# A change to a kernel

A Trainium2 kernel in raw Bass. Each change is traced through the code before it is run; then its result is given, and at the end why.

## The inputs

The reference program's inputs, by name, type and shape:

~~~text
dense_ctx: float32 [512, 16]
ids: int32 [512, 39]
tbl_0: float32 [125000, 16]
tbl_1: float32 [125000, 16]
tbl_2: float32 [1250, 16]
tbl_3: float32 [1250, 16]
tbl_4: float32 [12500, 16]
tbl_5: float32 [1000, 16]
tbl_6: float32 [1250, 16]
tbl_7: float32 [125000, 16]
tbl_8: float32 [1000, 16]
tbl_9: float32 [1000, 16]
tbl_10: float32 [1000, 16]
tbl_11: float32 [1250, 16]
tbl_12: float32 [1250, 16]
tbl_13: float32 [1250, 16]
tbl_14: float32 [1250, 16]
tbl_15: float32 [1250, 16]
tbl_16: float32 [12500, 16]
tbl_17: float32 [1000, 16]
tbl_18: float32 [12500, 16]
tbl_19: float32 [1000, 16]
tbl_20: float32 [1250, 16]
tbl_21: float32 [125000, 16]
tbl_22: float32 [125000, 16]
tbl_23: float32 [125000, 16]
tbl_24: float32 [1250, 16]
tbl_25: float32 [125000, 16]
tbl_26: float32 [125000, 16]
tbl_27: float32 [1000, 16]
tbl_28: float32 [125000, 16]
tbl_29: float32 [12500, 16]
tbl_30: float32 [12500, 16]
tbl_31: float32 [1000, 16]
tbl_32: float32 [1250, 16]
tbl_33: float32 [12500, 16]
tbl_34: float32 [12500, 16]
tbl_35: float32 [125000, 16]
tbl_36: float32 [1250, 16]
tbl_37: float32 [125000, 16]
tbl_38: float32 [1250, 16]
W_top1: float32 [400, 512]
b_top1: float32 [512]
W_top2: float32 [512, 256]
b_top2: float32 [256]
W_top3: float32 [256, 1]
L0_rec_W0: float32 [128, 1521]
L0_rec_b0: float32 [128]
L0_rec_W1: float32 [128, 4992]
L0_rec_b1: float32 [128]
L0_rec_W2: float32 [128, 4992]
L0_rec_b2: float32 [128]
~~~

## The kernel

This version passes the check below.

~~~python
from contextlib import ExitStack
import concourse.bass as bass
from concourse import mybir
F32 = mybir.dt.float32
F32R = mybir.dt.float32r
I32 = mybir.dt.int32
ALU = mybir.AluOpType
ACT = mybir.ActivationFunctionType
AX = mybir.AxisListType
P = 128
BATCH, FIELDS, DIM, HID = 512, 39, 16, 128
CTX = 16
TOP1, TOP2 = 512, 256
TILE_B = P // DIM
TILES = 4
GROUP_B = TILE_B * TILES
GROUP_N = P * TILES
GROUPS = BATCH // GROUP_B
NT = GROUPS * TILES
QUARTERS = P // GROUP_B
PER_Q = -(-FIELDS // QUARTERS)
SHORT_Q = FIELDS - PER_Q * (QUARTERS - 1)
COLS = QUARTERS * PER_Q
REPS, CHUNKS = 3, 7
ROWS = REPS * FIELDS
LAST_ROWS = 2 * FIELDS
HALF = (FIELDS - 1) // 2
BANK_F = 4
BANKS = -(-FIELDS // BANK_F)
LAST_F = FIELDS - BANK_F * (BANKS - 1)
GRAM = FIELDS + 1
ACT_BANKS = (1, 2, 4, 5, 7, 8, 9)
DVE_BANKS = (0, 3, 6)
N_ACT, N_DVE = len(ACT_BANKS), len(DVE_BANKS)
ACT_RING, DVE_RING = 4, 2
RING = ACT_RING + DVE_RING
PARTS = BANK_F + 1
DVE_ORDER = (("sum before", 8), ("scale", 0), ("sum before", 9), ("scale", 3), ("fold before", 0), ("sum", 1),
             ("sum", 3), ("sum", 2), ("scale", 6), ("sum", 4), ("sum", 6), ("sum", 5), ("sum", 7))
SUM_ORDER = (1, 3, 2, 4, 6, 5, 7, 8, 9)
N_SUM = len(SUM_ORDER)
GRAM_AT = 3
GRAM_COPY_AT = 4
PAIRS_OF_TILE = ((0, 1), (2, 3, 4), (5, 6), ())
GATHERS_OF_TILE = (3, 2, 2, 3)
LAYER0_SLOTS = ((1, 3), (1, 6), (1, 9), (2, 2), (2, 5), (2, 8), (3, 1))
HIGH_SLOT = (3, 2)
LOW_AT = 3
Z0_AT = 6
DIMS_SLOT = (0, 4)
THREE_SLOT = (1, 9)
TURN_SLOT = (3, 8)
COPY_SLOT = (3, 9)
WARM = 24
DIMS_TURN = 7
EARLY = 3
PLAIN = 8
SPLIT_RING = 4
def fields_of(m):
    return BANK_F if m < BANKS - 1 else LAST_F
def tower(nc, dense_ctx, ids, table, bases, W_top1, b_top1, W_top2, b_top2, W_top3,
          W0, b0, W1, b1, W2, b2, out):
    ctx = ExitStack()
    with ctx:
        def sb(name, shape, dt=F32):
            return ctx.enter_context(nc.sbuf_tensor(name, shape, dt))
        def pb(name):
            return ctx.enter_context(nc.psum_tensor(name, [P, 512], F32))
        def sem(name):
            return ctx.enter_context(nc.semaphore(name))
        ident = sb("ident", [P, P])
        mask = sb("mask", [P, TILE_B])
        ids_all = sb("ids_all", [P, GROUPS, PER_Q], I32)
        base = sb("base", [P, PER_Q], I32)
        idx = [sb(f"idx{u}", [P, PER_Q], I32) for u in range(2)]
        emb = [sb(f"emb{u}", [P, PER_Q, DIM]) for u in range(2)]
        embq = [sb(f"embq{u}", [P, DIM, PER_Q]) for u in range(2)]
        embt = sb("embt", [2 * GROUP_B, DIM, COLS])
        x0t = [sb(f"x0t{u}", [P, TILES, COLS]) for u in range(2)]
        x0a = sb("x0a", [P, TILES, COLS])
        x0t3 = sb("x0t3", [P, TILES, ROWS])
        x0r = sb("x0r", [ROWS, GROUP_N])
        late = sb("late", [P, CHUNKS * GROUP_N])
        x1h = [sb(f"x1h{u}", [P, GROUP_N], F32R) for u in range(2)]
        x1l = [sb(f"x1l{u}", [P, GROUP_N], F32R) for u in range(2)]
        w0t = sb("w0t", [ROWS, CHUNKS, HID])
        w1h = sb("w1h", [P, FIELDS * HID], F32R)
        w1l = sb("w1l", [P, FIELDS * HID], F32R)
        w2t = sb("w2t", [P, FIELDS, HID])
        b1c = sb("b1c", [P, HID])
        acc = [sb(f"acc{u}", [P, HID, PARTS]) for u in range(2)]
        x2 = [sb(f"x2_{u}", [P, HID]) for u in range(2)]
        bdiag = [sb(f"bdiag{u}", [P, TILE_B, GRAM]) for u in range(2)]
        spare = [sb(f"spare{i}", [P, BATCH]) for i in range(2 + TOP1 // P + TOP2 // P)]
        gram = sb("gram", [P, GRAM, BATCH])
        z0raw = sb("z0raw", [P, BATCH])
        b0c = sb("b0c", [P, 1])
        b2c = sb("b2c", [P, 1])
        b0s = sb("b0s", [P, 1])
        b2s = sb("b2s", [P, 1])
        wt3 = sb("wt3", [P, TOP2 // P])
        bt1 = sb("bt1", [P, TOP1 // P])
        bt2 = sb("bt2", [P, TOP2 // P])
        dctx = sb("dctx", [P, BATCH // P, CTX])
        yrow = x0r[0:1, :]
        flat = gram[:, :, :].rearrange("p c b -> p (c b)")
        w1raw = flat[:, 0:FIELDS * HID]
        w2raw = flat[:, 5120:5120 + FIELDS * HID]
        w0raw = flat[:, 10240:10240 + FIELDS * FIELDS]
        w0sym = flat[:, 12288:12288 + CHUNKS * ROWS]
        pairs = late[0:ROWS, :].rearrange("p (c n) -> p c n", c=CHUNKS)
        wt1 = late[:, 0:3 * TOP1].rearrange("p (c n) -> p c n", c=3)
        wt2 = late[:, 3 * TOP1:3 * TOP1 + TOP1 // P * TOP2].rearrange("p (c n) -> p c n", n=TOP2)
        wt1c = late[0:CTX, 5 * GROUP_N:6 * GROUP_N]
        dctxt = late[0:CTX, 6 * GROUP_N:7 * GROUP_N]
        z0s, z2s = spare[0:2]
        h1 = spare[2:2 + TOP1 // P]
        h2 = spare[2 + TOP1 // P:2 + TOP1 // P + TOP2 // P]
        w2h, w2l = w1h, w1l
        gram_h = [b[:, :] for b in x1h] + [w1h[:, i * BATCH:(i + 1) * BATCH] for i in range(SPLIT_RING - 2)]
        gram_l = [b[:, :] for b in x1l] + [w1l[:, i * BATCH:(i + 1) * BATCH] for i in range(SPLIT_RING - 2)]
        x0d = nc.dram_tensor("x0_scratch", [2, 2 * FIELDS, GROUP_N], F32, kind="Internal").ap()
        yb = [pb(f"yb{i}") for i in range(RING)]
        ya, yd = yb[0:ACT_RING], yb[ACT_RING:RING]
        p0 = pb("p0")
        pq = pb("pq")
        ids_in = sem("ids_in")
        idx_ready = sem("idx_ready")
        gathered = [sem(f"gathered{u}") for u in range(2)]
        embq_ready = sem("embq_ready")
        embt_in = sem("embt_in")
        w0_in = sem("w0_in")
        w1_in = sem("w1_in")
        w2_in = [sem(f"w2_in{h}") for h in range(2)]
        small_in = sem("small_in")
        b1_in = sem("b1_in")
        dense_in = sem("dense_in")
        consts = sem("consts")
        w0_sym = sem("w0_sym")
        w_turned = sem("w_turned")
        w_hi = sem("w_hi")
        w_lo = sem("w_lo")
        sp_waited = sem("sp_waited")
        x0a_in = sem("x0a_in")
        x0t_in = [sem(f"x0t_in{u}") for u in range(2)]
        x0t3_ready = sem("x0t3_ready")
        x0_turned = sem("x0_turned")
        x0r_ready = sem("x0r_ready")
        x0d_out = sem("x0d_out")
        rolled_in = [sem(f"rolled_in{h}") for h in range(2)]
        pairs_ready = sem("pairs_ready")
        l0_done = sem("l0_done")
        x1h_ready = sem("x1h_ready")
        x1l_ready = sem("x1l_ready")
        z0_ready = sem("z0_ready")
        bank_ready = sem("bank_ready")
        act_scaled = sem("act_scaled")
        dve_scaled = sem("dve_scaled")
        summed = sem("summed")
        x2_ready = sem("x2_ready")
        bdiag_ready = sem("bdiag_ready")
        gram_done = sem("gram_done")
        gram_copied = sem("gram_copied")
        w2_high = sem("w2_high")
        w2_low = sem("w2_low")
        gram_high = sem("gram_high")
        gram_low = sem("gram_low")
        gram_used = sem("gram_used")
        z2_done = sem("z2_done")
        z_ready = sem("z_ready")
        ctx_turned = sem("ctx_turned")
        bias_ready = sem("bias_ready")
        h1_done = sem("h1_done")
        h1_ready = sem("h1_ready")
        h2_done = sem("h2_done")
        h2_ready = sem("h2_ready")
        y_done = sem("y_done")
        y_ready = sem("y_ready")
        y_out = sem("y_out")
        def y_bank(t, m):
            if m in ACT_BANKS:
                return ya[(t * N_ACT + ACT_BANKS.index(m)) % ACT_RING]
            return yd[(t * N_DVE + DVE_BANKS.index(m)) % DVE_RING]
        def sums_by(T, m):
            return T * N_SUM + SUM_ORDER.index(m) + 1
        def at_least(T, n):
            return not isinstance(T, int) or T >= n
        W_BANKS = -(-FIELDS // 4)
        W0_BANKS = -(-CHUNKS // 4)
        TURNS = W0_BANKS + 2 * W_BANKS
        W2_HALF = W_BANKS // 2
        W2_CUT = W2_HALF * 4 * HID
        def split_weights(b):
            j = PLAIN + 4 * b
            return j * HID, min(j + 4, FIELDS) * HID
        W2_SPLITS = -(-(FIELDS - PLAIN) // 4)
        w2flat = w2t[:, :, :].rearrange("p j h -> p (j h)")
        block = ctx.enter_context(nc.Block())
        @block.sync
        def _(sp):
            sp.dma_start(base[:, :], bases).then_inc(ids_in, 16)
            sp.dma_start(ids_all[:, :, :], ids).then_inc(ids_in, 16)
            sp.dma_start(w0raw, W0).then_inc(w0_in, 16)
            sp.dma_start(w1raw, W1).then_inc(w1_in, 16)
            sp.dma_start(dctx[:, :, :], dense_ctx.rearrange("(c p) n -> p c n", p=P)).then_inc(small_in, 16)
            with nc.allow_non_contiguous_dma(reason="a few bias columns"):
                sp.dma_start(wt3[:, :], W_top3.rearrange("(c p) n -> p (c n)", p=P)).then_inc(small_in, 16)
                sp.dma_start(bt1[:, :], b_top1.rearrange("(c p) -> p c", p=P)).then_inc(small_in, 16)
                sp.dma_start(bt2[:, :], b_top2.rearrange("(c p) -> p c", p=P)).then_inc(small_in, 16)
            def samples(g, u):
                for h in range(QUARTERS):
                    sp.dma_start(embt[u * GROUP_B:(u + 1) * GROUP_B, :, h * PER_Q:(h + 1) * PER_Q],
                                 embq[u][h * GROUP_B:(h + 1) * GROUP_B, :, :]).then_inc(embt_in, 16)
            def columns(dst, g, u, done):
                for t in range(TILES):
                    b = u * GROUP_B + t * TILE_B
                    sp.dma_start(dst[:, t, :], embt[b:b + TILE_B, :, :]).then_inc(done, 16)
            def store_fields(g, u):
                sp.wait_ge(x0r_ready, g + 1)
                sp.dma_start(x0d[u, :, :], x0r[0:2 * FIELDS, :]).then_inc(x0d_out, 16)
            def load_rolled(g, u):
                sp.wait_ge(x0d_out, (g + 1) * 16)
                for h, (c0, c1) in enumerate(((0, EARLY), (EARLY, CHUNKS))):
                    for q in range(REPS):
                        n = c1 - c0 - (1 if q == REPS - 1 and c1 == CHUNKS else 0)
                        first = x0d[u, c0 + CHUNKS * q:c0 + CHUNKS * q + FIELDS, :]
                        row = first.ap[0][0]
                        src = bass.AP(first.tensor, first.offset, [[row, FIELDS], [row, n], [1, GROUP_N]])
                        sp.dma_start(pairs[q * FIELDS:(q + 1) * FIELDS, c0:c0 + n, :], src).then_inc(rolled_in[h], 16)
            def early_columns(g, u):
                if at_least(g, 1):
                    sp.wait_ge(x0t3_ready, g)
                    sp.sem_inc(sp_waited, 1)
                sp.wait_ge(embt_in, (g + 1) * (16 * QUARTERS))
                columns(x0a, g, u, x0a_in)
            def prepare(g, u):
                sp.wait_ge(embq_ready, g + 1)
                samples(g, u)
                early_columns(g, u)
                store_fields(g, u)
                load_rolled(g, u)
            def period(g, u, more=2):
                if more > 0:
                    if at_least(g, 1):
                        sp.wait_ge(act_scaled, g * (TILES * N_ACT))
                        sp.sem_inc(sp_waited, 1)
                        sp.wait_ge(dve_scaled, g * (TILES * N_DVE))
                        sp.sem_inc(sp_waited, 1)
                        sp.wait_ge(bdiag_ready, g * TILES)
                    columns(x0t[1 - u], g + 1, 1 - u, x0t_in[1 - u])
                if more > 1:
                    prepare(g + 2, u)
            def load_w2(h):
                w = slice(h * W2_CUT, (h + 1) * W2_CUT if h == 0 else FIELDS * HID)
                sp.dma_start(w2raw[:, w], W2[:, w]).then_inc(w2_in[h], 16)
            sp.wait_ge(embq_ready, 1)
            samples(0, 0)
            load_w2(0)
            early_columns(0, 0)
            load_w2(1)
            store_fields(0, 0)
            sp.wait_ge(embq_ready, 2)
            samples(1, 1)
            load_rolled(0, 0)
            columns(x0t[0], 0, 0, x0t_in[0])
            early_columns(1, 1)
            store_fields(1, 1)
            load_rolled(1, 1)
            period(0, 0)
            period(1, 1)
            with sp.Fori(1, GROUPS // 2 - 1) as it:
                period(it * 2, 0)
                period(it * 2 + 1, 1)
            period(GROUPS - 2, 0, 1)
            sp.wait_ge(l0_done, GROUPS)
            sp.dma_start(wt1, W_top1[0:3 * P, :].rearrange("(c p) n -> p c n", p=P)).then_inc(dense_in, 16)
            sp.dma_start(wt1c, W_top1[3 * P:3 * P + CTX, :]).then_inc(dense_in, 16)
            sp.dma_start(wt2, W_top2.rearrange("(c p) n -> p c n", p=P)).then_inc(dense_in, 16)
            sp.wait_ge(y_ready, 1)
            sp.dma_start(out.rearrange("b n -> n b"), yrow).then_inc(y_out, 16)
            sp.wait_ge(y_out, 16)
        @block.gpsimd
        def _(pool):
            def rows_of(g, u):
                pool.tensor_tensor(idx[u][:, 0:SHORT_Q], ids_all[:, g, 0:SHORT_Q] if isinstance(g, int) else
                                   ids_all[:, bass.ds(g, 1), 0:SHORT_Q].rearrange("p g i -> p (g i)"),
                                   base[:, 0:SHORT_Q], ALU.add).then_inc(idx_ready, 1)
                n = (QUARTERS - 1) * GROUP_B
                pool.tensor_tensor(idx[u][0:n, SHORT_Q:PER_Q], ids_all[0:n, g, SHORT_Q:PER_Q] if isinstance(g, int) else
                                   ids_all[0:n, bass.ds(g, 1), SHORT_Q:PER_Q].rearrange("p g i -> p (g i)"),
                                   base[0:n, SHORT_Q:PER_Q], ALU.add).then_inc(idx_ready, 1)
            def gather(u, i):
                n = P if i < SHORT_Q else (QUARTERS - 1) * GROUP_B
                pool.indirect_dma_start(emb[u][0:n, i, :], None, table[:, :],
                                        bass.IndirectOffsetOnAxis(idx[u][0:n, i:i + 1], 0)).then_inc(gathered[u], 16)
            pool.memset(ident[:, :], 1.0).then_inc(consts, 1)
            pool.memset(mask[:, :], 1.0).then_inc(consts, 1)
            pool.wait_ge(consts, 1)
            pool.affine_select(out=ident[:, :], in_=ident[:, :], compare_op=ALU.is_equal, fill=0.0,
                               base=0, pattern=[[-1, P]], channel_multiplier=1).then_inc(consts, 1)
            pool.wait_ge(consts, 3)
            pool.affine_select(out=mask[:, :], in_=mask[:, :], compare_op=ALU.is_ge, fill=0.0,
                               base=0, pattern=[[-DIM, TILE_B]], channel_multiplier=1).then_inc(consts, 1)
            pool.wait_ge(consts, 4)
            pool.affine_select(out=mask[:, :], in_=mask[:, :], compare_op=ALU.is_ge, fill=0.0,
                               base=DIM - 1, pattern=[[DIM, TILE_B]], channel_multiplier=-1).then_inc(consts, 1)
            pool.wait_ge(consts, 5)
            for u in range(2):
                pool.tensor_copy(bdiag[u][:, :, FIELDS], mask[:, :]).then_inc(consts, 1)
            for u in range(2):
                pool.memset(emb[u][:, :, :], 0.0).then_inc(consts, 1)
            pool.wait_ge(consts, 9)
            pool.wait_ge(ids_in, 16 * 2)
            for u in range(2):
                rows_of(u, u)
                pool.wait_ge(idx_ready, 2 * (u + 1))
                for i in range(PER_Q):
                    gather(u, i)
            pool.wait_ge(embq_ready, 1)
            rows_of(2, 0)
            pool.wait_ge(idx_ready, 2 * 3)
            for i in range(PER_Q):
                gather(0, i)
            def spread(g, t, u):
                T = g * TILES + t
                if t == 0:
                    pool.wait_ge(x0t_in[u], (g + 2 - u) * (8 * TILES))
                if at_least(T, 2):
                    pool.wait_ge(gram_done, T - 1)
                pool.tensor_tensor(bdiag[t % 2][:, :, 0:FIELDS],
                                   mask[:, :, None].to_broadcast([P, TILE_B, FIELDS]),
                                   x0t[u][:, t, None, 0:FIELDS].to_broadcast([P, TILE_B, FIELDS]),
                                   ALU.mult).then_inc(bdiag_ready, 1)
            def pair_chunk(g, c):
                rows = ROWS if c < CHUNKS - 1 else LAST_ROWS
                if c == 0:
                    pool.wait_ge(x0r_ready, g + 1)
                if c in (0, EARLY):
                    pool.wait_ge(rolled_in[c // EARLY], (g + 1) * (16 * REPS))
                pool.tensor_tensor(pairs[0:rows, c, :], pairs[0:rows, c, :], x0r[0:rows, :],
                                   ALU.mult).then_inc(pairs_ready, 1)
            def period(g, u, more):
                todo = list(range(PER_Q)) if more > 1 else []
                if more > 1:
                    pool.wait_ge(embq_ready, g + 2)
                    rows_of(g + 3, 1 - u)
                    pool.wait_ge(idx_ready, 2 * (g + 4))
                for t in range(TILES):
                    spread(g, t, u)
                    for i in range(GATHERS_OF_TILE[t]):
                        if todo:
                            gather(1 - u, todo.pop(0))
                    if more > 0:
                        for c in PAIRS_OF_TILE[t]:
                            pair_chunk(g + 1, c)
            period(0, 0, 2)
            with pool.Fori(0, GROUPS // 2 - 2) as it:
                period(it * 2 + 1, 1, 2)
                period(it * 2 + 2, 0, 2)
            period(GROUPS - 3, 1, 1)
            period(GROUPS - 2, 0, 1)
            period(GROUPS - 1, 1, 0)
            for b in range(W2_SPLITS):
                lo, hi = split_weights(b)
                pool.wait_ge(w2_high, b + 1)
                pool.tensor_tensor(w2l[:, lo:hi], w2flat[:, lo:hi], w2h[:, lo:hi].bitcast(F32),
                                   ALU.subtract).then_inc(w2_low, 1)
        @block.scalar
        def _(act):
            act.wait_ge(ids_in, 16 * 2)
            with nc.allow_non_contiguous_dma(reason="a few bias columns"):
                act.dma_start(b0c[:, :], b0.rearrange("(p n) -> p n", n=1)).then_inc(small_in, 16)
                act.dma_start(b2c[:, :], b2.rearrange("(p n) -> p n", n=1)).then_inc(small_in, 16)
            act.dma_start(b1c[:, :], b1.rearrange("(a h) -> a h", a=1).to_broadcast([P, HID])).then_inc(b1_in, 16)
            def copy_weights(n):
                act.wait_ge(w_turned, n + 1)
                if n < W0_BANKS:
                    for i in range(4 * n, min(4 * n + 4, CHUNKS)):
                        rows = ROWS if i < CHUNKS - 1 else LAST_ROWS
                        op = act.activation(w0t[0:rows, i, :], yb[n % RING][0:rows, (i % 4) * HID:(i % 4 + 1) * HID], ACT.Copy)
                    op.then_inc(w_hi, 1)
                else:
                    j = 4 * (n - W0_BANKS)
                    w = min(4, FIELDS - j) * HID
                    act.activation(w1h[:, j * HID:j * HID + w], yb[n % RING][:, 0:w], ACT.Copy).then_inc(w_hi, 1)
            def copy_fields(g):
                act.wait_ge(x0_turned, g + 1)
                if at_least(g, 1):
                    act.wait_ge(pairs_ready, g * CHUNKS)
                act.activation(x0r[:, :], pq[0:ROWS, :], ACT.Copy).then_inc(x0r_ready, 1)
            def dims_outside(g, half_g, u):
                act.wait_ge(gathered[u], (half_g + 1) * (16 * PER_Q))
                if at_least(g, 2):
                    act.wait_ge(embt_in, (g - 1) * (16 * QUARTERS))
                act.activation(embq[u][:, :, :], emb[u][:, :, :].rearrange("p i d -> p d i"),
                               ACT.Copy).then_inc(embq_ready, 1)
            def three_times(g):
                act.wait_ge(x0a_in, (g + 1) * (16 * TILES))
                if at_least(g, 1):
                    act.wait_ge(x0_turned, g)
                act.activation(x0t3[:, :, :].rearrange("p t (r j) -> p t r j", r=REPS),
                               x0a[:, :, None, 0:FIELDS].to_broadcast([P, TILES, REPS, FIELDS]),
                               ACT.Copy).then_inc(x0t3_ready, 1)
            def high_part(g, u):
                act.wait_ge(l0_done, g + 1)
                if at_least(g, 2):
                    act.wait_ge(bank_ready, (g - 1) * (TILES * BANKS))
                act.activation(x1h[u][:, :], p0[:, :], ACT.Identity, bias=b0c[:, :]).then_inc(x1h_ready, 1)
            def copy_gram(T):
                act.wait_ge(gram_done, T + 1)
                act.activation(gram[:, :, bass.ds(T * TILE_B, TILE_B)],
                               pq[:, 0:TILE_B * GRAM].rearrange("p (b c) -> p c b", c=GRAM),
                               ACT.Copy).then_inc(gram_copied, 1)
            def scale(g, t, u, m):
                T = g * TILES + t
                if t == 0 and m == ACT_BANKS[0]:
                    act.wait_ge(x0t_in[u], (g + 2 - u) * (8 * TILES))
                act.wait_ge(bank_ready, T * BANKS + m + 1)
                y = y_bank(t, m)
                for i in range(fields_of(m)):
                    j = BANK_F * m + i
                    part = y[:, i * HID:(i + 1) * HID]
                    op = act.activation(part, part, ACT.Copy, scale=x0t[u][:, t, j:j + 1])
                op.then_inc(act_scaled, 1)
            def period(g, half_g, u, more):
                for t in range(TILES):
                    T = g * TILES + t
                    for m in range(BANKS):
                        if m in ACT_BANKS:
                            scale(g, t, u, m)
                        if more > 0 and (t, m) == HIGH_SLOT:
                            high_part(g + 1, 1 - u)
                        if more > 1 and (t, m) == DIMS_SLOT:
                            dims_outside(g + 2, half_g + 1, u)
                        if more > 1 and (t, m) == THREE_SLOT:
                            three_times(g + 2)
                        if more > 1 and (t, m) == COPY_SLOT:
                            copy_fields(g + 2)
                        if m == GRAM_COPY_AT and at_least(T, 2):
                            copy_gram(T - 2)
            for n in range(W0_BANKS):
                copy_weights(n)
            for n in range(W0_BANKS, W0_BANKS + W_BANKS):
                if n == DIMS_TURN:
                    dims_outside(0, 0, 0)
                copy_weights(n)
            three_times(0)
            dims_outside(1, 0, 1)
            copy_fields(0)
            act.wait_ge(small_in, 16 * 6)
            act.activation(b0s[:, :], b0c[:, :], ACT.Copy, scale=float(DIM)).then_inc(bias_ready, 1)
            act.activation(b2s[:, :], b2c[:, :], ACT.Copy, scale=float(DIM)).then_inc(bias_ready, 1)
            act.wait_ge(b1_in, 16)
            for u in range(2):
                act.activation(acc[u][:, :, BANK_F], b1c[:, :], ACT.Copy).then_inc(bias_ready, 1)
            three_times(1)
            high_part(0, 0)
            copy_fields(1)
            period(0, 0, 0, 2)
            period(1, 0, 1, 2)
            with act.Fori(1, GROUPS // 2 - 1) as it:
                period(it * 2, it, 0, 2)
                period(it * 2 + 1, it, 1, 2)
            period(GROUPS - 2, GROUPS // 2 - 1, 0, 1)
            period(GROUPS - 1, GROUPS // 2 - 1, 1, 0)
            def w2_high_part(b):
                lo, hi = split_weights(b)
                if b == 0:
                    act.wait_ge(bank_ready, NT * BANKS)
                act.activation(w2h[:, lo:hi], w2flat[:, lo:hi], ACT.Copy).then_inc(w2_high, 1)
            def gram_high_part(i):
                r = i % SPLIT_RING
                if i == 0:
                    act.wait_ge(gram_copied, NT)
                if i >= SPLIT_RING:
                    act.wait_ge(gram_used, i - SPLIT_RING + 1)
                act.activation(gram_h[r], gram[:, PLAIN + i, :], ACT.Copy).then_inc(gram_high, 1)
            copy_gram(NT - 2)
            for b in range(W2_SPLITS // 2):
                w2_high_part(b)
            copy_gram(NT - 1)
            for i in range(FIELDS - PLAIN):
                gram_high_part(i)
                if 1 <= i <= W2_SPLITS - W2_SPLITS // 2:
                    w2_high_part(W2_SPLITS // 2 + i - 1)
                if i == 2 * SPLIT_RING:
                    act.wait_ge(ctx_turned, 1)
                    act.activation(dctxt, yd[0][0:CTX, :], ACT.Copy).then_inc(z_ready, 1)
                    act.wait_ge(z0_ready, GROUPS)
                    act.activation(z0s[:, :], z0raw[:, :], ACT.Identity, bias=b0s[:, :]).then_inc(z_ready, 1)
            act.wait_ge(z2_done, 1)
            act.activation(z2s[:, :], p0[:, :], ACT.Identity, bias=b2s[:, :]).then_inc(z_ready, 1)
            for c in range(TOP1 // P):
                act.wait_ge(h1_done, c + 1)
                act.activation(h1[c][:, :], yb[c][:, :], ACT.Relu, bias=bt1[:, c:c + 1]).then_inc(h1_ready, 1)
            for c in range(TOP2 // P):
                act.wait_ge(h2_done, c + 1)
                act.activation(h2[c][:, :], yd[c][:, :], ACT.Relu, bias=bt2[:, c:c + 1]).then_inc(h2_ready, 1)
            act.wait_ge(y_done, 1)
            act.activation(yrow, p0[0:1, :], ACT.Copy).then_inc(y_ready, 1)
        @block.vector
        def _(dve):
            dve.wait_ge(w0_in, 16)
            step = FIELDS + 1
            def cut(at, n):
                return w0raw[:, at:at + step * (n - 1) + 1:step]
            for s in range(HALF + 1):
                at = (s % CHUNKS) * ROWS + (s // CHUNKS) * FIELDS
                n = FIELDS - s
                if s == 0:
                    dve.tensor_copy(w0sym[:, at:at + FIELDS], cut(0, FIELDS)).then_inc(w0_sym, 1)
                else:
                    dve.tensor_tensor(w0sym[:, at:at + n], cut(s, n), cut(FIELDS * s, n), ALU.add).then_inc(w0_sym, 1)
                    dve.tensor_tensor(w0sym[:, at + n:at + FIELDS], cut(step * n + s - FIELDS, s),
                                      cut(step * n + FIELDS * (s - FIELDS), s), ALU.add).then_inc(w0_sym, 1)
            def low_weights(n):
                k = n - W0_BANKS
                j = 4 * (k % W_BANKS)
                w = min(4, FIELDS - j) * HID
                dve.wait_ge(w_turned, n + 1)
                if k < W_BANKS:
                    dve.wait_ge(w_hi, n + 1)
                    dve.tensor_tensor(w1l[:, j * HID:j * HID + w], yb[n % RING][:, 0:w],
                                      w1h[:, j * HID:j * HID + w].bitcast(F32), ALU.subtract).then_inc(w_lo, 1)
                else:
                    dve.tensor_copy(w2t[:, j:j + w // HID, :].rearrange("p j h -> p (j h)"),
                                    yb[n % RING][:, 0:w]).then_inc(w_lo, 1)
            def low_part(g, u):
                dve.wait_ge(x1h_ready, g + 1)
                dve.scalar_tensor_tensor(out=x1l[u][:, :], in0=p0[:, :], scalar=b0c[:, :],
                                         in1=x1h[u][:, :].bitcast(F32), op0=ALU.add,
                                         op1=ALU.subtract).then_inc(x1l_ready, 1)
            def sum_dims(g):
                dve.wait_ge(l0_done, g + 1)
                dve.tensor_reduce(z0raw[:, bass.ds(g * GROUP_B, GROUP_B)],
                                  p0[:, :].rearrange("p (b d) -> p b d", d=DIM), AX.X,
                                  ALU.add).then_inc(z0_ready, 1)
            def parts(y, n):
                return y[:, 0:n * HID].rearrange("p (j h) -> p h j", h=HID)
            def scale(g, t, u, m):
                T = g * TILES + t
                if t == 0 and m == DVE_BANKS[0]:
                    dve.wait_ge(x0t_in[u], (g + 2 - u) * (8 * TILES))
                dve.wait_ge(bank_ready, T * BANKS + m + 1)
                y = y_bank(t, m)
                if m == DVE_BANKS[0]:
                    if at_least(T, 2):
                        dve.wait_ge(x2_ready, T - 1)
                    dve.tensor_tensor(acc[t % 2][:, :, 0:BANK_F], parts(y, BANK_F),
                                      x0t[u][:, t, None, BANK_F * m:BANK_F * (m + 1)].to_broadcast([P, HID, BANK_F]),
                                      ALU.mult).then_inc(dve_scaled, 1)
                    return
                y = y[:, :].rearrange("p (j h) -> p j h", h=HID)
                dve.tensor_tensor(y, y, x0t[u][:, t, BANK_F * m:BANK_F * (m + 1), None].to_broadcast([P, BANK_F, HID]),
                                  ALU.mult).then_inc(dve_scaled, 1)
            def add_bank(T, t, m):
                n = fields_of(m)
                if m == SUM_ORDER[0]:
                    dve.wait_ge(dve_scaled, T * N_DVE + 1)
                else:
                    dve.wait_ge(summed, sums_by(T, m) - 1)
                if m in ACT_BANKS:
                    dve.wait_ge(act_scaled, T * N_ACT + ACT_BANKS.index(m) + 1)
                else:
                    dve.wait_ge(dve_scaled, T * N_DVE + DVE_BANKS.index(m) + 1)
                part = acc[t % 2][:, :, 0:n]
                dve.tensor_tensor(part, part, parts(y_bank(t, m), n), ALU.add).then_inc(summed, 1)
            def fold(T, t):
                dve.wait_ge(summed, (T + 1) * N_SUM)
                if at_least(T, 2):
                    dve.wait_ge(gram_done, T - 1)
                dve.tensor_reduce(x2[t % 2][:, :], acc[t % 2][:, :, :], AX.X, ALU.add).then_inc(x2_ready, 1)
            def period(g, u, more):
                for t in range(TILES):
                    T = g * TILES + t
                    for kind, m in DVE_ORDER:
                        if kind == "scale":
                            scale(g, t, u, m)
                        elif kind == "sum":
                            add_bank(T, t, m)
                        elif at_least(T, 1):
                            if kind == "sum before":
                                add_bank(T - 1, (t + TILES - 1) % TILES, m)
                            else:
                                fold(T - 1, (t + TILES - 1) % TILES)
                        if more and t == TILES - 1 and (kind, m) == ("scale", LOW_AT):
                            low_part(g + 1, 1 - u)
                        if more and t == TILES - 1 and (kind, m) == ("sum", Z0_AT):
                            sum_dims(g + 1)
            for n in range(W0_BANKS, TURNS):
                low_weights(n)
            dve.wait_ge(x0r_ready, 1)
            for c in range(CHUNKS):
                rows = ROWS if c < CHUNKS - 1 else LAST_ROWS
                if c in (0, EARLY):
                    dve.wait_ge(rolled_in[c // EARLY], 16 * REPS)
                dve.tensor_tensor(pairs[0:rows, c, :], pairs[0:rows, c, :], x0r[0:rows, :],
                                  ALU.mult).then_inc(pairs_ready, 1)
            low_part(0, 0)
            sum_dims(0)
            dve.wait_ge(bias_ready, 4)
            period(0, 0, True)
            period(1, 1, True)
            with dve.Fori(1, GROUPS // 2 - 1) as it:
                period(it * 2, 0, True)
                period(it * 2 + 1, 1, True)
            period(GROUPS - 2, 0, True)
            period(GROUPS - 1, 1, False)
            for kind, m in DVE_ORDER:
                if kind == "sum before":
                    add_bank(NT - 1, TILES - 1, m)
            fold(NT - 1, TILES - 1)
            for i in range(FIELDS - PLAIN):
                r = i % SPLIT_RING
                if i >= SPLIT_RING:
                    dve.wait_ge(gram_used, i - SPLIT_RING + 1)
                dve.wait_ge(gram_high, i + 1)
                dve.tensor_tensor(gram_l[r], gram[:, PLAIN + i, :], gram_h[r].bitcast(F32),
                                  ALU.subtract).then_inc(gram_low, 1)
        @block.tensor
        def _(pe):
            pe.wait_ge(consts, 9)
            pe.wait_ge(w0_sym, 2 * HALF + 1)
            def wait_bank(n):
                if n < W0_BANKS + RING:
                    if n >= RING:
                        pe.wait_ge(w_hi, n - RING + 1)
                else:
                    pe.wait_ge(w_lo, n - RING - W0_BANKS + 1)
            def turn_weights(n):
                if n >= RING:
                    wait_bank(n)
                if n == W0_BANKS:
                    pe.wait_ge(w1_in, 16)
                for h in range(2):
                    if n == W0_BANKS + W_BANKS + h * W2_HALF:
                        pe.wait_ge(w2_in[h], 16)
                if n < W0_BANKS:
                    for i in range(4 * n, min(4 * n + 4, CHUNKS)):
                        rows = ROWS if i < CHUNKS - 1 else LAST_ROWS
                        op = pe.transpose(yb[n % RING][0:rows, (i % 4) * HID:(i % 4 + 1) * HID],
                                          w0sym[:, i * ROWS:i * ROWS + rows], ident[:, :])
                else:
                    raw = w1raw if n < W0_BANKS + W_BANKS else w2raw
                    j0 = 4 * ((n - W0_BANKS) % W_BANKS)
                    for j in range(j0, min(j0 + 4, FIELDS)):
                        op = pe.transpose(yb[n % RING][:, (j - j0) * HID:(j - j0 + 1) * HID],
                                          raw[:, j * HID:(j + 1) * HID], ident[:, :])
                op.then_inc(w_turned, 1)
            def turn_fields(g):
                pe.wait_ge(x0t3_ready, g + 1)
                if at_least(g, 1):
                    pe.wait_ge(x0r_ready, g)
                if at_least(g, 2):
                    pe.wait_ge(gram_copied, (g - 1) * TILES - 2)
                for t in range(TILES):
                    op = pe.transpose(pq[0:ROWS, t * P:(t + 1) * P], x0t3[:, t, :], ident[:, :])
                op.then_inc(x0_turned, 1)
            def layer0(g, c):
                if c == 0 and at_least(g, 1):
                    pe.wait_ge(x1h_ready, g)
                    pe.wait_ge(x1l_ready, g)
                    pe.wait_ge(z0_ready, g)
                rows = ROWS if c < CHUNKS - 1 else LAST_ROWS
                pe.wait_ge(pairs_ready, g * CHUNKS + c + 1)
                op = pe.matmul(p0[:, :], w0t[0:rows, c, :], pairs[0:rows, c, :],
                               start=(c == 0), stop=(c == CHUNKS - 1))
                if c == CHUNKS - 1:
                    op.then_inc(l0_done, 1)
            def gram_product(T, p, turned):
                pe.wait_ge(x2_ready, T + 1)
                pe.wait_ge(bdiag_ready, T + 1)
                if at_least(T, 1):
                    pe.wait_ge(gram_copied, T)
                pe.wait_ge(x0r_ready, turned)
                pe.matmul(pq[:, 0:TILE_B * GRAM], x2[p][:, :], bdiag[p][:, :, :].rearrange("p b c -> p (b c)"),
                          start=True, stop=True).then_inc(gram_done, 1)
            def bank_free(T, m):
                if m == DVE_BANKS[0]:
                    pe.wait_ge(dve_scaled, T * N_DVE + 1)
                else:
                    pe.wait_ge(summed, sums_by(T, m))
            def layer1_bank(g, t, u, m):
                T = g * TILES + t
                of, ring = (ACT_BANKS, ACT_RING) if m in ACT_BANKS else (DVE_BANKS, DVE_RING)
                k = of.index(m)
                if k >= ring:
                    bank_free(T, of[k - ring])
                elif at_least(T, 1):
                    bank_free(T - 1, of[k - ring])
                y = y_bank(t, m)
                w = fields_of(m) * HID
                at = BANK_F * m * HID
                cols = slice(t * P, (t + 1) * P)
                hi, lo = x1h[u][:, cols], x1l[u][:, cols]
                pe.matmul(y[:, 0:w], hi, w1h[:, at:at + w], start=True, stop=False)
                pe.matmul(y[:, 0:w], hi, w1l[:, at:at + w], start=False, stop=False)
                pe.matmul(y[:, 0:w], lo, w1h[:, at:at + w], start=False,
                          stop=True).then_inc(bank_ready, 1)
            def period(g, u, more):
                pe.wait_ge(x1h_ready, g + 1)
                pe.wait_ge(x1l_ready, g + 1)
                for t in range(TILES):
                    T = g * TILES + t
                    for m in range(BANKS):
                        layer1_bank(g, t, u, m)
                        if m == GRAM_AT and at_least(T, 2):
                            gram_product(T - 2, t % 2, g + 2 if more else GROUPS)
                        if (t, m) == TURN_SLOT and more > 1:
                            turn_fields(g + 2)
                        if (t, m) in LAYER0_SLOTS and more > 0:
                            layer0(g + 1, LAYER0_SLOTS.index((t, m)))
            for n in range(W0_BANKS + W_BANKS):
                turn_weights(n)
            turn_fields(0)
            for n in range(W0_BANKS + W_BANKS, TURNS):
                turn_weights(n)
            for i in range(WARM):
                pe.transpose(p0[:, 0:P], ident[:, :], ident[:, :])
            pe.wait_ge(w_hi, W0_BANKS)
            for c in range(CHUNKS):
                layer0(0, c)
            turn_fields(1)
            pe.wait_ge(w_hi, W0_BANKS + W_BANKS)
            pe.wait_ge(w_lo, 2 * W_BANKS)
            period(0, 0, 2)
            period(1, 1, 2)
            with pe.Fori(1, GROUPS // 2 - 1) as it:
                period(it * 2, 0, 2)
                period(it * 2 + 1, 1, 2)
            period(GROUPS - 2, 0, 1)
            period(GROUPS - 1, 1, 0)
            pe.wait_ge(small_in, 16 * 6)
            pe.wait_ge(summed, sums_by(NT - 1, DVE_BANKS[1]))
            for c in range(BATCH // P):
                op = pe.transpose(yd[0][0:CTX, c * P:(c + 1) * P], dctx[:, c, :], ident[:, :])
            op.then_inc(ctx_turned, 1)
            gram_product(NT - 2, 0, GROUPS)
            def layer2_plain(h):
                cols = slice(h * BATCH // 2, (h + 1) * BATCH // 2)
                for j in range(PLAIN):
                    pe.matmul(p0[:, cols], w2t[:, j, :], gram[:, j, cols], start=(h == 0 and j == 0), stop=False)
            pe.wait_ge(gram_copied, NT // 2)
            layer2_plain(0)
            gram_product(NT - 1, 1, GROUPS)
            pe.wait_ge(gram_copied, NT)
            layer2_plain(1)
            for i in range(FIELDS - PLAIN):
                r, j = i % SPLIT_RING, PLAIN + i
                w = slice(j * HID, (j + 1) * HID)
                pe.wait_ge(w2_high, i // 4 + 1)
                pe.wait_ge(gram_high, i + 1)
                pe.matmul(p0[:, :], w2h[:, w], gram_h[r], start=False, stop=False)
                pe.wait_ge(w2_low, i // 4 + 1)
                pe.matmul(p0[:, :], w2l[:, w], gram_h[r], start=False, stop=False)
                pe.wait_ge(gram_low, i + 1)
                op = pe.matmul(p0[:, :], w2h[:, w], gram_l[r], start=False, stop=(j == FIELDS - 1))
                op.then_inc(z2_done if j == FIELDS - 1 else gram_used, 1)
            pe.wait_ge(z_ready, 2)
            pe.wait_ge(dense_in, 16 * 3)
            pe.wait_ge(summed, NT * N_SUM)
            for c in range(TOP1 // P):
                cols = slice(c * P, (c + 1) * P)
                pe.matmul(yb[c][:, :], wt1[:, 0, cols], z0s[:, :], start=True, stop=False)
                pe.matmul(yb[c][:, :], wt1[:, 1, cols], gram[:, FIELDS, :], start=False, stop=False)
                pe.matmul(yb[c][:, :], wt1c[:, cols], dctxt, start=False, stop=False)
            pe.wait_ge(z_ready, 3)
            for c in range(TOP1 // P):
                pe.matmul(yb[c][:, :], wt1[:, 2, c * P:(c + 1) * P], z2s[:, :], start=False,
                          stop=True).then_inc(h1_done, 1)
            for c in range(TOP1 // P):
                pe.wait_ge(h1_ready, c + 1)
                for o in range(TOP2 // P):
                    op = pe.matmul(yd[o][:, :], wt2[:, c, o * P:(o + 1) * P], h1[c][:, :],
                                   start=(c == 0), stop=(c == TOP1 // P - 1))
                    if c == TOP1 // P - 1:
                        op.then_inc(h2_done, 1)
            for c in range(TOP2 // P):
                pe.wait_ge(h2_ready, c + 1)
                op = pe.matmul(p0[0:1, :], wt3[:, c:c + 1], h2[c][:, :], start=(c == 0), stop=(c == TOP2 // P - 1))
            op.then_inc(y_done, 1)
_REST = ["W_top1", "b_top1", "W_top2", "b_top2", "W_top3", "L0_rec_W0", "L0_rec_b0",
         "L0_rec_W1", "L0_rec_b1", "L0_rec_W2", "L0_rec_b2"]
def kernel(**inputs):
    import numpy as _np
    import concourse.bacc as _bacc
    from concourse import mybir as _mybir
    from concourse.bass_utils import run_bass_kernel_spmd as _run
    nc = _bacc.Bacc("TRN2", target_bir_lowering=False, num_devices=1,
                     dynamic_dma_scratch_size=8192)
    arrays, aps = {}, {}
    tables = [_np.asarray(inputs[f"tbl_{j}"]) for j in range(FIELDS)]
    begins = [0]
    for t in tables[:-1]:
        begins.append(begins[-1] + t.shape[0])
    begins += [0] * (COLS - FIELDS)
    laid = {"table": _np.concatenate(tables, axis=0),
            "bases": _np.repeat(_np.array(begins, _np.int32).reshape(QUARTERS, PER_Q), GROUP_B, axis=0)}
    given = _np.asarray(inputs["ids"])
    ids = _np.zeros((BATCH, COLS), given.dtype)
    ids[:, :FIELDS] = given
    laid["ids"] = ids.reshape(GROUPS, GROUP_B, QUARTERS, PER_Q).transpose(2, 1, 0, 3).reshape(P, GROUPS, PER_Q)
    for name in ["dense_ctx", "ids", "table", "bases"] + _REST:
        a = _np.ascontiguousarray(laid[name] if name in laid else inputs[name])
        arrays[f"in_{name}_dram"] = a
        aps[name] = nc.dram_tensor(f"in_{name}_dram", a.shape, _mybir.dt.from_np(a.dtype),
                                   kind="ExternalInput").ap()
    out = nc.dram_tensor("out_0_dram", (BATCH, 1), _mybir.dt.float32, kind="ExternalOutput").ap()
    tower(nc, aps["dense_ctx"], aps["ids"], aps["table"], aps["bases"], *[aps[n] for n in _REST], out)
    r = _run(nc, [arrays], core_ids=[0])
    return r.results[0]["out_0_dram"]
~~~

## The check

Each version is built for the chip and then run in the instruction-level simulator with its race detector on. The run must end, and the outputs must be finite and agree with the reference within bounds. A version can fail by a data race, a semaphore race, a deadlock, NaN or inf, wrong values, a read of memory that it has not written, or a refusal by the build. The simulator fills memory that was never written with NaN and refuses most reads of bytes that still belong to an earlier tile.

## Change 1, to the kernel above

~~~diff
--- before.py
+++ after.py
@@ -34,10 +34,9 @@
 N_ACT, N_DVE = len(ACT_BANKS), len(DVE_BANKS)
 ACT_RING, DVE_RING = 4, 2
 RING = ACT_RING + DVE_RING
-PARTS = BANK_F + 1
-DVE_ORDER = (("sum before", 8), ("scale", 0), ("sum before", 9), ("scale", 3), ("fold before", 0), ("sum", 1),
-             ("sum", 3), ("sum", 2), ("scale", 6), ("sum", 4), ("sum", 6), ("sum", 5), ("sum", 7))
-SUM_ORDER = (1, 3, 2, 4, 6, 5, 7, 8, 9)
+DVE_ORDER = (("sum before", 8), ("scale", 0), ("sum before", 9), ("sum", 1), ("fold before", 0), ("scale", 3),
+             ("fold before", 1), ("sum", 2), ("sum", 4), ("scale", 6), ("sum", 5), ("sum", 7))
+SUM_ORDER = (0, 1, 3, 2, 4, 6, 5, 7, 8, 9)
 N_SUM = len(SUM_ORDER)
 GRAM_AT = 3
 GRAM_COPY_AT = 4
@@ -46,7 +45,7 @@
 LAYER0_SLOTS = ((1, 3), (1, 6), (1, 9), (2, 2), (2, 5), (2, 8), (3, 1))
 HIGH_SLOT = (3, 2)
 LOW_AT = 3
-Z0_AT = 6
+Z0_AT = 7
 DIMS_SLOT = (0, 4)
 THREE_SLOT = (1, 9)
 TURN_SLOT = (3, 8)
@@ -88,7 +87,7 @@
         w1l = sb("w1l", [P, FIELDS * HID], F32R)
         w2t = sb("w2t", [P, FIELDS, HID])
         b1c = sb("b1c", [P, HID])
-        acc = [sb(f"acc{u}", [P, HID, PARTS]) for u in range(2)]
+        acc = [sb(f"acc{u}", [P, BANK_F * HID]) for u in range(2)]
         x2 = [sb(f"x2_{u}", [P, HID]) for u in range(2)]
         bdiag = [sb(f"bdiag{u}", [P, TILE_B, GRAM]) for u in range(2)]
         spare = [sb(f"spare{i}", [P, BATCH]) for i in range(2 + TOP1 // P + TOP2 // P)]
@@ -155,8 +154,8 @@
         z0_ready = sem("z0_ready")
         bank_ready = sem("bank_ready")
         act_scaled = sem("act_scaled")
-        dve_scaled = sem("dve_scaled")
         summed = sem("summed")
+        halved = sem("halved")
         x2_ready = sem("x2_ready")
         bdiag_ready = sem("bdiag_ready")
         gram_done = sem("gram_done")
@@ -244,7 +243,7 @@
                     if at_least(g, 1):
                         sp.wait_ge(act_scaled, g * (TILES * N_ACT))
                         sp.sem_inc(sp_waited, 1)
-                        sp.wait_ge(dve_scaled, g * (TILES * N_DVE))
+                        sp.wait_ge(summed, g * (TILES * N_SUM))
                         sp.sem_inc(sp_waited, 1)
                         sp.wait_ge(bdiag_ready, g * TILES)
                     columns(x0t[1 - u], g + 1, 1 - u, x0t_in[1 - u])
@@ -450,9 +449,6 @@
             act.wait_ge(small_in, 16 * 6)
             act.activation(b0s[:, :], b0c[:, :], ACT.Copy, scale=float(DIM)).then_inc(bias_ready, 1)
             act.activation(b2s[:, :], b2c[:, :], ACT.Copy, scale=float(DIM)).then_inc(bias_ready, 1)
-            act.wait_ge(b1_in, 16)
-            for u in range(2):
-                act.activation(acc[u][:, :, BANK_F], b1c[:, :], ACT.Copy).then_inc(bias_ready, 1)
             three_times(1)
             high_part(0, 0)
             copy_fields(1)
@@ -535,41 +531,47 @@
                 dve.tensor_reduce(z0raw[:, bass.ds(g * GROUP_B, GROUP_B)],
                                   p0[:, :].rearrange("p (b d) -> p b d", d=DIM), AX.X,
                                   ALU.add).then_inc(z0_ready, 1)
-            def parts(y, n):
-                return y[:, 0:n * HID].rearrange("p (j h) -> p h j", h=HID)
+            def field(x, i):
+                return x[:, i * HID:(i + 1) * HID]
             def scale(g, t, u, m):
                 T = g * TILES + t
                 if t == 0 and m == DVE_BANKS[0]:
                     dve.wait_ge(x0t_in[u], (g + 2 - u) * (8 * TILES))
                 dve.wait_ge(bank_ready, T * BANKS + m + 1)
-                y = y_bank(t, m)
+                y, a = y_bank(t, m), acc[t % 2]
                 if m == DVE_BANKS[0]:
                     if at_least(T, 2):
+                        dve.wait_ge(halved, T - 1)
                         dve.wait_ge(x2_ready, T - 1)
-                    dve.tensor_tensor(acc[t % 2][:, :, 0:BANK_F], parts(y, BANK_F),
-                                      x0t[u][:, t, None, BANK_F * m:BANK_F * (m + 1)].to_broadcast([P, HID, BANK_F]),
-                                      ALU.mult).then_inc(dve_scaled, 1)
+                    n = BANK_F - 1
+                    dve.tensor_tensor(a[:, 0:n * HID].rearrange("p (j h) -> p j h", h=HID),
+                                      y[:, 0:n * HID].rearrange("p (j h) -> p j h", h=HID),
+                                      x0t[u][:, t, 0:n, None].to_broadcast([P, n, HID]), ALU.mult)
+                    dve.scalar_tensor_tensor(out=field(a, n), in0=field(y, n), scalar=x0t[u][:, t, n:n + 1],
+                                             in1=b1c[:, :], op0=ALU.mult, op1=ALU.add).then_inc(summed, 1)
                     return
-                y = y[:, :].rearrange("p (j h) -> p j h", h=HID)
-                dve.tensor_tensor(y, y, x0t[u][:, t, BANK_F * m:BANK_F * (m + 1), None].to_broadcast([P, BANK_F, HID]),
-                                  ALU.mult).then_inc(dve_scaled, 1)
+                dve.wait_ge(summed, sums_by(T, m) - 1)
+                for i in range(BANK_F):
+                    j = BANK_F * m + i
+                    op = dve.scalar_tensor_tensor(out=field(a, i), in0=field(y, i), scalar=x0t[u][:, t, j:j + 1],
+                                                  in1=field(a, i), op0=ALU.mult, op1=ALU.add)
+                op.then_inc(summed, 1)
             def add_bank(T, t, m):
-                n = fields_of(m)
-                if m == SUM_ORDER[0]:
-                    dve.wait_ge(dve_scaled, T * N_DVE + 1)
-                else:
-                    dve.wait_ge(summed, sums_by(T, m) - 1)
-                if m in ACT_BANKS:
-                    dve.wait_ge(act_scaled, T * N_ACT + ACT_BANKS.index(m) + 1)
-                else:
-                    dve.wait_ge(dve_scaled, T * N_DVE + DVE_BANKS.index(m) + 1)
-                part = acc[t % 2][:, :, 0:n]
-                dve.tensor_tensor(part, part, parts(y_bank(t, m), n), ALU.add).then_inc(summed, 1)
-            def fold(T, t):
-                dve.wait_ge(summed, (T + 1) * N_SUM)
+                dve.wait_ge(summed, sums_by(T, m) - 1)
+                dve.wait_ge(act_scaled, T * N_ACT + ACT_BANKS.index(m) + 1)
+                part = acc[t % 2][:, 0:fields_of(m) * HID]
+                dve.tensor_tensor(part, part, y_bank(t, m)[:, 0:fields_of(m) * HID], ALU.add).then_inc(summed, 1)
+            def fold(T, t, k):
+                a = acc[t % 2]
+                if k == 0:
+                    dve.wait_ge(summed, (T + 1) * N_SUM)
+                    dve.tensor_tensor(a[:, 0:2 * HID], a[:, 0:2 * HID], a[:, 2 * HID:4 * HID],
+                                      ALU.add).then_inc(halved, 1)
+                    return
+                dve.wait_ge(halved, T + 1)
                 if at_least(T, 2):
                     dve.wait_ge(gram_done, T - 1)
-                dve.tensor_reduce(x2[t % 2][:, :], acc[t % 2][:, :, :], AX.X, ALU.add).then_inc(x2_ready, 1)
+                dve.tensor_tensor(x2[t % 2][:, :], field(a, 0), field(a, 1), ALU.add).then_inc(x2_ready, 1)
             def period(g, u, more):
                 for t in range(TILES):
                     T = g * TILES + t
@@ -582,7 +584,7 @@
                             if kind == "sum before":
                                 add_bank(T - 1, (t + TILES - 1) % TILES, m)
                             else:
-                                fold(T - 1, (t + TILES - 1) % TILES)
+                                fold(T - 1, (t + TILES - 1) % TILES, m)
                         if more and t == TILES - 1 and (kind, m) == ("scale", LOW_AT):
                             low_part(g + 1, 1 - u)
                         if more and t == TILES - 1 and (kind, m) == ("sum", Z0_AT):
@@ -598,7 +600,7 @@
                                   ALU.mult).then_inc(pairs_ready, 1)
             low_part(0, 0)
             sum_dims(0)
-            dve.wait_ge(bias_ready, 4)
+            dve.wait_ge(b1_in, 16)
             period(0, 0, True)
             period(1, 1, True)
             with dve.Fori(1, GROUPS // 2 - 1) as it:
@@ -609,7 +611,8 @@
             for kind, m in DVE_ORDER:
                 if kind == "sum before":
                     add_bank(NT - 1, TILES - 1, m)
-            fold(NT - 1, TILES - 1)
+            for k in range(2):
+                fold(NT - 1, TILES - 1, k)
             for i in range(FIELDS - PLAIN):
                 r = i % SPLIT_RING
                 if i >= SPLIT_RING:
@@ -676,10 +679,7 @@
                 pe.matmul(pq[:, 0:TILE_B * GRAM], x2[p][:, :], bdiag[p][:, :, :].rearrange("p b c -> p (b c)"),
                           start=True, stop=True).then_inc(gram_done, 1)
             def bank_free(T, m):
-                if m == DVE_BANKS[0]:
-                    pe.wait_ge(dve_scaled, T * N_DVE + 1)
-                else:
-                    pe.wait_ge(summed, sums_by(T, m))
+                pe.wait_ge(summed, sums_by(T, m))
             def layer1_bank(g, t, u, m):
                 T = g * TILES + t
                 of, ring = (ACT_BANKS, ACT_RING) if m in ACT_BANKS else (DVE_BANKS, DVE_RING)
~~~

### Trace

1. The diff, hunk by hunk.
- Constants: `PARTS` goes. `DVE_ORDER` and `SUM_ORDER` change, with bank 0 now in `SUM_ORDER`, so `N_SUM` is 10. `Z0_AT` is 7.
- `acc` becomes `[P, 512]` per buffer.
- Semaphores: `dve_scaled` goes and `halved` arrives.
- SP waits `summed >= g*40` before loading `x0t[1-u]`.
- ACT no longer puts the bias in `acc`, and its wait on `b1_in` goes.
- DVE `scale`: bank 0 is a 3-field multiply plus a fused multiply-add with `b1c`. Banks 3 and 6 are four fused ops into `acc`. All of these count on `summed`.
- DVE `add_bank`: ACT banks only, flat layout.
- DVE `fold`: two steps through `halved` and `x2_ready`.
- DVE start waits `b1_in` instead of `bias_ready`, and the tail does both folds.
- PE `bank_free` always uses `summed >= sums_by(T, m)`.

2. Constants. GROUP_B is 32, GROUPS 16, NT 64. Per tile DVE increments `summed` for banks 0, 1, 3, 2, 4, 6, 5, 7, 8 and 9, which is ten and agrees with `N_SUM`. `(“sum”, 7)` exists, so `Z0_AT = 7` still fires `sum_dims` once per group.

3. Space. `acc` shrinks from 128*5 to 512 floats per buffer, so SBUF use falls.

4. Operand legality. The 3-field `tensor_tensor` reads y from PSUM and `x0t` from SBUF. Each `scalar_tensor_tensor` has `in0` in PSUM, `in1` in SBUF and an SBUF pointer scalar, all starting at partition 0. The Trainium skill's PSUM page allows a Vector instruction one tensor input from PSUM, and no op here has two. `fold` works on SBUF only. All are fp32.

5. Arithmetic. Bank 0 sets fields 0 to 2 to y*x and field 3 to y*x + b1. Banks 3 and 6 add four fields each, and bank 9 adds `fields_of(9)` = 3 fields, 384 columns. The fold adds fields {0,1} to {2,3}, then 0 to 1. The bias enters once and the total matches the old sum. The first write of `acc` is bank 0, covering all 512 columns before any read. `b1c` is written by the DMA on `b1_in`, for which DVE waits.

6. Do the unsignalled ops inside `scale` leave a hole? Bank 0's first op carries no increment, and the second does. The Trainium skill's PSUM page calls the Vector queue strict FIFO, and the ops touch disjoint fields. The next reader, `add_bank(T, t, 1)`, waits `summed >= 10T+1`. The four ops for bank 3 also use disjoint fields and each reads only its own. These close on the last op's increment in the in-order stream.

7. Order of `summed`, run by hand. Tile 0 issues scale 0 (1), sum 1 (2), scale 3 (3), sum 2 (4), sum 4 (5), scale 6 (6), sum 5 (7), sum 7 (8). Tile 1 then begins with `("sum before", 8), ("scale", 0), ("sum before", 9)`: bank 8 of tile 0 gives 9, bank 0 of tile 1 gives 10, bank 9 of tile 0 gives 11. But `sums_by(0, 9)` is 10 and `sums_by(1, 0)` is 11. The two are exchanged at every tile boundary. In general, value 10T comes from bank 0 of T, and 10T+1 from bank 9 of T-1. Which waits rest on the exchanged values?

8. DVE's own waits.
- `add_bank(T-1, 9)` waits `>= 10T-1`, reached by bank 8 of T-1, which is its true predecessor.
- `add_bank(T, 1)` waits `>= 10T+1`, which includes both bank 0 of T and bank 9 of T-1.
- `fold(T-1, k=0)` waits only `>= 10T`, one short, but it stands after sum 1 of T, whose wait for 10T+1 already blocked the queue. The fold is ordered after bank 9.
- `fold` k=1 waits `halved >= T`.
- Bank 0 of T waits `halved` and `x2_ready >= T-1`, so the folds of T-2 are finished.

9. SP waits `summed >= 40g`, met by bank 0 of tile 4g. The buffer overwritten, `x0t[1-u]`, was last read on DVE by scale 6 of tile 4g-1, at count 40g-4. `add_bank` does not read `x0t`. Bank 0 of tile 4g needs `x0t[u]`, loaded in the previous SP period, so no cycle arises.

10. PE's waits. `bank_free(T, 0)` waits 10T+1, late but safe; DVE reaches bank 9 of T-1 without needing bank 6 of T. Banks 3, 1, 2 and the others up to 8 match their counts. `bank_free(T-1, 9)` is the remaining one. In `layer1_bank`, m = 5 has k = 3 in `ACT_BANKS`, so `of[k - ring]` = `of[-1]` = 9, and PE waits `summed >= sums_by(T-1, 9)` = 10T.

11. Is it the same physical bank? For T = 1: m = 5 gives (7+3)%4 = 2, `ya[2]`. Bank 9 of tile 0 gives 6%4 = 2, `ya[2]`. A middle tile, T = 6 (t = 2): (14+3)%4 = 1, and t = 1 bank 9 gives (7+6)%4 = 1. Across a group, t = 0 bank 5 gives 3 and t = 3 bank 9 gives 27%4 = 3. Always the same.

12. So at T = 1, PE waits for 10, which bank 0 of tile 1 supplies. That op reads `yd[1]` (3%2) and depends on `bank_ready >= 11`, not on bank 9. The next DVE op, `add_bank(0, 0, 9)`, reads `ya[2]`, while PE may start its `start=True` matmul there. Does another edge order them? Before m = 5 PE passes frees of banks 5, 7, 8, 3 and 6 of tile 0, all at counts 9 or below. `layer0(1, 0)` at slot (1, 3) waits `pairs_ready` from Pool, whose `spread` and `rolled_in` chain does not depend on bank 9. For T >= 2, `gram_product(T-2)` needs `x2_ready >= T-1`, the fold of tile T-2, made in tile T-1, also before bank 9 of T-1. PE's wait for 10T+1 appears only at m = 6, after the write. No edge closes it.

13. ACT too: its in-place scaling of bank 9 of T-1 is ordered before PE only through `add_bank`'s wait on `act_scaled`. Bank 0 of T does not wait for that, so ACT's access is also unordered with PE's write. Before the change bank 0 counted on `dve_scaled`, so the sum for bank 9 really made its own count.

14. Is it a semaphore race instead? All `summed` increments come from DVE in queue order, so the 10T-th is always the same instruction. The wait names a definite but wrong producer, so the fault is in data ordering.

15. Tail and removed waits. After tile 63 only sums 8 and 9 follow, giving 639 and 640. `fold` waits 640 and PE waits `NT * N_SUM` = 640, so no hang. The `yd[0]` reuse waits for bank 3 of tile 63, which uses (9+1)%2 = 0, the last user of `yd[0]`. `bias_ready` has no waiter left, but `b0s` and `b2s` are read much later on ACT, after waits on PE and DVE chains that follow later ACT increments such as `x1h_ready`.

16. Weighing. Arithmetic, space, operands and liveness hold. The fault is the exchanged count: PE's write of bank 5 of tile T can meet DVE's read, and ACT's scaling, of bank 9 of tile T-1 in one PSUM bank. It occurs from T = 1 on, and nothing orders the pair on any schedule. The Trainium skill's PSUM page says such overlap of two engines on a bank and quadrant is a collision. A data race should be reported first; wrong values would only be its consequence.

Verdict before the run: it fails with a data race (chance of passing: 4 in 100).

### Result

The version failed with a data race.

~~~text
PsumBankConflict: PSUM bank conflict (core 0): PE WRITE(yb2) and the earlier Activation WRITE(yb2) both use PSUM bank 2, partitions 0-31, and nothing orders them: the earlier instruction is Activation instruction #57 and engine PE is only synchronized with Activation instructions through #54.
Prior Instruction I-775 : ACT Activation out=[dt.float32@yb2_set+256:[[512, 128], [1, 128]]] in=[dt.float32@yb2_set+256:[[512, 128], [1, 128]], 0, dt.float32@x0t0_set+38:[[160, 128], [1, 1]], 0] func=ActivationFunctionType.Copy  update:S[act_scaled]++1
Current Instruction I-3802 :  PE Matmult wait:S[summed]>=10 out=[dt.float32@yb2_set:[[512, 128], [1, 512]]] in=[dt.float32r@w1h_set+2560:[[4992, 128], [1, 512]], dt.float32r@x1h0_set+128:[[512, 128], [1, 128]]] start_tensor_calc=True stop_tensor_calc=False tile_size=(128, 128) tile_position=(0, 0) 
~~~

## Trying a fix

Steps 7, 10, 12 and 13 found this fault. PE's `summed>=10` for bank 5 of tile 1 on `yb2` is met by bank 0 of tile 1, while ACT instruction #57 may still scale bank 9 of tile 0. A repair must make count 10T belong to bank 9; exchanging two entries of `DVE_ORDER` does so for every wait.

~~~diff
--- before.py
+++ after.py
@@ -35,5 +35,5 @@
 ACT_RING, DVE_RING = 4, 2
 RING = ACT_RING + DVE_RING
-DVE_ORDER = (("sum before", 8), ("scale", 0), ("sum before", 9), ("sum", 1), ("fold before", 0), ("scale", 3),
+DVE_ORDER = (("sum before", 8), ("sum before", 9), ("scale", 0), ("sum", 1), ("fold before", 0), ("scale", 3),
              ("fold before", 1), ("sum", 2), ("sum", 4), ("scale", 6), ("sum", 5), ("sum", 7))
 SUM_ORDER = (0, 1, 3, 2, 4, 6, 5, 7, 8, 9)
~~~

DVE now adds bank 9 of tile T-1 at count 10T, after its wait on `act_scaled`, and bank 0 of tile T at 10T+1, so every `sums_by` value names its own bank. Bank 9 needs only PE and ACT work of tile T-1, which does not wait for bank 0 of T, so no cycle is expected. The total stays 640. The remaining risk is a second fault hidden behind the first, perhaps in the unsignalled fused operations. Chance of passing: 91 in 100.

The patched version passed the check.

The run confirms the exchanged counts as the cause and raises no second fault; it passed in the simulator, and the patched version was not run on a chip. The patch cures the fault: bank 9 of T-1 now makes count 10T. It gives up the overlap in which DVE could start bank 0 of T while ACT still scaled bank 9 of T-1. A counter for bank 0 apart from `summed`, as `dve_scaled` was, could keep that overlap. Moving count 10T to bank 9 is also not the only repair, as "must" suggests: in the order of change 1, `bank_free(T-1, 9)` could wait for 10T+1, the count that the sum of bank 9 made there.

## Why change 1 failed

The deciding rule is that a wait covers only the instructions whose increments meet it and what is ordered before them; it comes from the code and the message. Before the change bank 0 counted on `dve_scaled`, so the last `summed` count of a tile was the sum of bank 9, after its `act_scaled` wait. A chip would be exposed too (not run): PE could overwrite bank 9 before it is summed, and accesses that overlap in time would collide as step 16 describes.

The trace in hindsight. The forecast was right, by the right cause. Steps 7 and 10 to 12 decided it. Step 13 names the ACT pair that the message reports.

Steps 13 and 16 go too far: "ACT's access is also unordered" and "nothing orders the pair on any schedule". At the first tile of groups 1 to 14, `gram_product` at m = 3 waits `x0r_ready` for g+2. ACT makes that count in `copy_fields`, after scaling bank 9 of tile 4g-1. There ACT is ordered and only DVE's read stays open. At T = 1 the claim holds.

Step 12 overlooks this edge, but its finding about DVE's sum stands. The patched version's pass, in the simulator only, settles the doubts on operands, space and the tail.

To carry over. When an instruction's increment is moved onto a counter whose values come from an order table, list the increments in issue order across the tile boundary and compare each with the number the table assigns before trusting a bank-reuse wait.
